# A change to a kernel

A Trainium2 kernel in raw Bass for eight cores. Each change is traced through the code before it is run; then its result is given, and at the end why.

## The inputs

From the reference program:

~~~python
kernel_name = 'mk_conv_preact_d2_conv_nhwc192_r2_f5de6b'
~~~

The reference program's inputs, by name, type and shape, before any split over the cores:

~~~text
x: float32 [16, 32, 32, 96]
L0_conv_Wq: float32 [96, 8, 32]
L0_conv_bq: float32 [8, 32]
L0_conv_Wk: float32 [98, 8, 32]
L0_conv_bk: float32 [8, 32]
L0_conv_Wv: float32 [98, 8, 32]
L0_conv_bv: float32 [8, 32]
L0_conv_Wo: float32 [8, 32, 96]
L0_conv_bo: float32 [96]
L1_conv_A: float32 [96, 96]
L1_conv_Bv: float32 [96]
L1_conv_Cv: float32 [96]
L1_conv_Dv: float32 [96]
L1_conv_res_scale: float32 [1]
~~~

## The kernel

This version passes the check below. Parts that the changes do not touch are left out, as marked.

~~~python
import concourse.bass as bass
from concourse import mybir
from contextlib import ExitStack
def after(eng, semaphore, count):
    if count > 0:
        eng.wait_ge(semaphore, count)
def scan_pieces(chunks, length, groups, ends_first):
    pieces, place, last = [], {}, length - 1
    def piece(name, powers, c0, c1, j, shift, src_j, *needs):
        place[name] = len(pieces)
        pieces.append((powers, c0, c1, j, shift, src_j, max([place[n] + 1 for n in needs], default=0)))
    def inside(c):
        return f"inside{next(n for n, (c0, c1) in enumerate(groups) if c0 <= c < c1)}.{last}"
    def end(c, powers):
        before = inside(0) if c == 1 else f"end{c - 1}"
        piece(f"end{c}", powers, c, c + 1, length - len(powers), 1, last, before, *([inside(c)] if inside(c) in place else []))
    for j in range(1, length):
        for n, (c0, c1) in enumerate(groups):
# ... lines 19 to 31 left out
def pieces_through(pieces, chunk):
    return max(n for n, p in enumerate(pieces) if p[1] <= chunk < p[2]) + 1
def conv_attention_scan(nc, ins, out, shape, heads, depth, groups):
    B, H, W, C = shape
    f32 = mybir.dt.float32
    ALU, ACT, AX = mybir.AluOpType, mybir.ActivationFunctionType, mybir.AxisListType
    P = 128
    N_TOK = H * W
    HP, WP = H + 2, W + 2
    BR, BC = 4, 8
    KR, KC = BR + 2, BC + 2
    NB, NQ, NK, KPAD = W // BC, BR * BC, KR * KC, 64
    STRIPS = H // BR
    SLOTS = B * STRIPS
    HG = heads // 2
    QC = NB * NQ
    CA = C + 3
    NSEQ = H + W + 2
    CHUNK = 4
    CHUNKS = H // CHUNK
    HALF = H // 2
    MEMBERS = C // groups
# ... lines 54 to 63 stand in the diff
    x_v = ins["x"].rearrange("b h w c -> b (h w c)").rearrange("b (p n) -> b p n", p=P)
    y_v = out.rearrange("b h w c -> b (h w c)").rearrange("b (p n) -> b p n", p=P)
    PLACES = ("early", "mid", "late", "end")
    JOBS = {(-1, n): job for n, job in enumerate([("XT", 0, 0), ("XT", 0, 1), ("G1", 0), ("K", 0, 0, 0), ("K", 0, 0, 1)])}
# ... lines 68 to 75 stand in the diff
    def done_at(job):
        return [JOBS[at] for at in ORDER].index(job) + 1
    def drains_to(job):
        return sum(drained_by_act(JOBS[at]) == drained_by_act(job) for at in ORDER[:done_at(job)])
    ctx = ExitStack()
    with ctx:
        def sb(name, dims, dt=f32):
            return ctx.enter_context(nc.sbuf_tensor(name, dims, dt))
        def pb(name, banks=1):
            return ctx.enter_context(nc.psum_tensor(name, [P, 512 * banks], f32))
        def sem(name):
            return ctx.enter_context(nc.semaphore(name))
        fixed_in = sb("fixed_in", [P, P + KPAD])
# ... lines 89 to 95 stand in the diff
        rows_in = sb("rows_in", [2, heads * depth + W + H])
        wv_rows, pos = rows_in[:, 0:heads * depth], rows_in[:, heads * depth:]
        wv_pos = sb("wv_pos", [P, 2, 2])
        drift = sb("drift", [2, C])
        lines = sb("lines", [C, W + H])
        fixed = sb("fixed", [C, N_TOK])
        powers = sb("powers", [C, 6, C])
        made_vecs = sb("made_vecs", [C, 2])
        A1, T1, A2, T2, A3, A4 = range(6)
        POWER = {1: A1, 2: A2, 3: A3, 4: A4}
        vecs = sb("vecs", [C, 5])
        bvec, cvec, dvec, res_vec, bovec = (vecs[:, n:n + 1] for n in range(5))
        drvec, minus_b = made_vecs[:, 0:1], made_vecs[:, 1:2]
        by_token = sb("by_token", [P, 2, NJ * C])
        x_cm = sb("x_cm", [C, N_TOK])
        xp = sb("xp", [CA, 2, HP * WP])
        x_res = sb("x_res", [C, 2, N_TOK])
# ... lines 113 to 122 stand in the diff
        probs = sb("probs", [P, 2, heads, KPAD])
        pt_sb = sb("pt_sb", [P, 2, HG, NB, NQ])
        o_sb = sb("o_sb", [P, 2, heads * depth])
        ot_sb = sb("ot_sb", [P, 2, 2, QC])
        x1 = sb("x1", [C, 2, N_TOK])
        STATS2 = 4
        stats2 = sb("stats2", [C, 2, STATS2, 6])
        gn2 = sb("gn2", [C, 2, 4])
        mean2 = gn2[:, :, 0:1]
        blank = sb("blank", [P, P])
# ... lines 133 to 138 left out
        direct = sb("direct", [C, 2, 2, H])
        weighed_lines = sb("weighed_lines", [C, 2, H])
        own = sb("own", [C, 2, N_TOK])
        weighed = sb("weighed", [C, 2, N_TOK])
        y_cm = sb("y_cm", [C, 2, NJ, P])
        score_ps = pb("score_ps", 2)
        score_banks = [score_ps[:, 0:512], score_ps[:, 512:1024]]
        pt_ps, op_ps, qt_ps, scan_ps, v_ps, job_ps = (pb(n) for n in ("pt_ps", "op_ps", "qt_ps", "scan_ps", "v_ps", "job_ps"))
        SCAN_BANKS = [[scan_ps], [v_ps, score_banks[0], qt_ps, score_banks[1]]]
        OUT_BANKS = [[job_ps, pt_ps], [qt_ps, op_ps]]
        LAST = SLOTS - 1
# ... lines 150 to 153 left out
        def heads_of(g):
            return slice(0, heads) if g is None else slice(HG * g, HG * g + HG)
        def pairs_of(g):
            return range(HG) if g is None else range(HG // 2 * g, HG // 2 * (g + 1))
        def scores_of(g):
            banks = score_ps[:, :].rearrange("p (r h k) -> p r h k", r=2, k=KPAD)[:, :, 0:HG, 0:NK]
# ... lines 160 to 168 left out
            return qt_ps[:, 2 * QC:4 * QC] if g is None else pt_bank(g)
        def proj_bank(s):
            return v_ps[0:C, 0:QC] if s in (LAST - 2, LAST) else op_ps[0:C, 3 * QC:4 * QC]
        NORM_ROWS = [(0, 2 * BR + 1), (2 * BR + 1, H)]
        BANK_OF = {("XT", 0, 1): score_banks[0], ("K", 0, 0, 1): pt_ps, ("K", 0, 1, 1): scan_ps} | {("K", 1, part, 1): scan_ps for part in range(len(K_ROWS[1]))}
        masked, scored, maxed, shifted, exped, recipd = (sem(n) for n in ("masked", "scored", "maxed", "shifted", "exped", "recipd"))
        ones_made = sem("ones_made")
        transposed, pt_ready, pv_done, o_ready = (sem(n) for n in ("transposed", "pt_ready", "pv_done", "o_ready"))
# ... lines 177 to 183 stand in the diff
        stats2_done, averaged2, guarded2, rstd2 = (sem(n) for n in ("stats2_done", "averaged2", "guarded2", "rstd2"))
        members_made = sem("members_made")
        g2_done = sem("g2_done")
        in_dve = [sem("in_dve0"), sem("in_dve1")]
        in_pool = [sem("in_pool0"), sem("in_pool1")]
        in_act = [sem("in_act0"), sem("in_act1")]
        scan_mm = [sem("scan_mm0"), sem("scan_mm1")]
        scan_add = [sem("scan_add0"), sem("scan_add1")]
# ... lines 192 to 209 left out
        pos_in = [sem("pos_in0"), sem("pos_in1")]
        values_zeroed, pads_zeroed, borders_zeroed = (sem(n) for n in ("values_zeroed", "pads_zeroed", "borders_zeroed"))
        blank_zeroed = sem("blank_zeroed")
        DRIFT_IN, SCAN_IN = 80, 32
        drift_done, drift_made, lines_made, fixed_made = (sem(n) for n in ("drift_done", "drift_made", "lines_made", "fixed_made"))
        dr_made = sem("dr_made")
        xp_img = [xp[:, i, :].rearrange("p (h w) -> p h w", w=WP) for i in range(2)]
        def key_part(i, part, keys):
            r0, n = K_ROWS[i][part]
            return keys.rearrange("p (r w) -> p r w", w=WP)[:, r0:r0 + n, :]
# ... lines 220 to 233 stand in the diff
            return act_drained if drained_by_act(job) else dve_drained
        def by_head(scores):
            return scores.rearrange("p (h k) -> p h k", k=KPAD)
        def pair_at(j):
            return 2 * (j % 2) + j // 2
        def columns(i, t0, t1):
            return state[:, i].rearrange("c a j n -> c (a j) n")[:, t0:t1, 0:W]
        def rows(i, t0, t1):
            return state[:, i].rearrange("c a j n -> c (a j) n")[:, t0:t1, W:W + H]
        def diagonal(i, k):
            return state[:, i].rearrange("c a j n -> c (a j) n")[:, :, W + H + k]
        POOL_CHUNKS = [[(0, 4), (4, 8)], [(0, 2), (2, 4), (4, 6)]]
        DVE_CHUNKS = (6, 8)
        POOL_ROWS = H // 2
        ALONG_CHUNKS = [[(0, 4), (4, 8)], [(0, 2), (2, 4), (4, 6), (6, 7), (7, 8)]]
        def diagonals(i):
            return state[:, i].rearrange("c a j n -> c n (a j)")[:, W + H:W + H + 2]
        LINES = [slice(0, (W + 1) * (H - 1) + 1, W + 1), slice(W - 1, (W - 1) * H + 1, W - 1)]
        SCAN_GROUPS = [(0, 3), (3, 6), (6, 8)]
        PIECES = [scan_pieces(CHUNKS, CHUNK, [(0, 4), (4, 8)], False), scan_pieces(CHUNKS, CHUNK, SCAN_GROUPS, True)]
        SCAN_FROM = SLOTS - 4
        SCAN_AT = [(SCAN_FROM, 3)] + [(s, k) for s in (SLOTS - 3, SLOTS - 2) for k in range(4)]
        TAIL_PIECES = range(len(SCAN_AT), len(PIECES[0]))
        NORM2_SLOT = STRIPS + 2
# ... lines 258 to 263 left out
        ROUNDS = [[(T1, None, A1)], [(A2, T1, A1), (T2, A1, T1)], [(A3, T1, A2), (A4, T2, A2)]]
        POWER_SLOT = 3
        block = ctx.enter_context(nc.Block())
        def chunk_rows(c0, c1):
            return slice(W * CHUNK * c0, W * CHUNK * c1)
# ... lines 269 to 272 left out
        def by_rows(ap):
            return ap.rearrange("c (h q j) -> c h q j", q=W // NJ, j=NJ)
        def y_half(i, u):
            n = NJ // 2
            return y_cm[:, i].rearrange("c j (h q) -> c h q j", q=W // NJ)[:, :, :, n * u:n * u + n]
# ... lines 278 to 281 left out
        def _(sp):
            sp.dma_start(ident, ins["constants"][:, 0:P]).then_inc(norm_in, 16)
            half = slice(NJ // 2 * C, NJ * C)
            sp.dma_start(by_token[:, 0, half], x_v[0][:, half]).then_inc(x_halves[1], 16)
            sp.dma_start(weights[:, :, :].rearrange("c k n -> c (k n)"), ins["weights"]).then_inc(weights_in, 16)
            sp.dma_start(xp[C:CA, 0, :], ins["pos_k"]).then_inc(pos_in[0], 16)
            for r in range(2):
                sp.dma_start(wv_rows[:, P * r:P * r + P].rearrange("c (g n) -> c g n", g=2), ins["rows"][:, 0:heads * depth].rearrange("c (g r n) -> c r g n", g=2, r=2)[:, r])\
                    .then_inc(drift_in, 16)
            sp.dma_start(pos, ins["rows"][:, heads * depth:]).then_inc(drift_in, 16)
            for hg in range(2):
                sp.dma_start(wo[2 * depth * hg:2 * depth * (hg + 1)], ins["wo"].rearrange("(r n) (g c) -> n g r c", r=2, g=2)[:, hg]).then_inc(drift_in, 16)
            sp.dma_start(fixed_in[:, P:], ins["constants"][:, P:]).then_inc(mask_in, 16)
            sp.dma_start(vecs[:, :], ins["vectors"]).then_inc(scan_in, 16)
# ... lines 296 to 313 stand in the diff
                    sp.wait_ge(out_copied[i], u + 1)
                    half = slice(NJ // 2 * C * u, NJ // 2 * C * (u + 1))
                    sp.dma_start(y_v[i][:, half], by_token[:, i, half]).then_inc(stored, 16)
            sp.wait_ge(stored, 16 * 4)
        @block.tensor
        def _(pe):
            def scores(s):
                i, n = divmod(s, STRIPS)
                pe.wait_ge(q_ready, s + 1)
                after(pe, masked, s)
                needed = next(p for p, (r0, rows_) in enumerate(K_ROWS[i]) if BR * n + KR <= r0 + rows_)
                for hg in range(2):
                    pe.wait_ge(drained(("K", i, needed, hg)), drains_to(("K", i, needed, hg)))
                    for r in range(2):
                        part = slice(2 * depth * r, 2 * depth * (r + 1))
                        for b in range(NB):
# ... lines 330 to 357 stand in the diff
                after(pe, pt_ready, s)
                if g == 1:
                    pe.wait_ge(drained(JOBS[ORDER[-1]]), drains_to(JOBS[ORDER[-1]]))
                for j in pairs_of(g):
                    src = probs[:, s % 2, 2 * j:2 * j + 2, :].rearrange("p h k -> p (h k)")
                    done = nc.tensor.transpose(pt_bank(g)[:, P * j:P * j + P], src, ident)
                done.then_inc(transposed, 1)
            def weighted(s, g=None):
                pe.wait_ge(v_loaded[s % VALUE_BUFS], loads_of(s))
                pe.wait_ge(pt_ready, count(s, g))
                if g is None:
                    after(pe, o_ready, s)
                    after(pe, x1_ready, s - 1)
                else:
                    pe.wait_ge(masked, count(s, g))
                for j in pairs_of(g):
                    for b in range(NB):
                        done = nc.tensor.matmul(o_bank(g)[NQ * b:NQ * b + NQ, 2 * DS * j:2 * DS * (j + 1)],
                                                pt_sb[:, s % 2, j, b, :], v_sb[:, s % VALUE_BUFS, b, :, pair_at(j), :], start=True, stop=True)
                done.then_inc(pv_done, 1)
            def turn(s, g=None):
                pe.wait_ge(o_ready, count(s, g))
                if g is None:
                    after(pe, ot_ready, s)
                    pe.wait_ge(q_ready, min(s + 4, SLOTS))
                for half in range(2) if g is None else [g]:
                    done = nc.tensor.transpose(ot_bank(g)[:, QC * half:QC * half + QC], o_sb[:, s % 2, P * half:P * half + P], ident)
                done.then_inc(turned, 1)
            def project(s):
                after(pe, x1_ready, s if s != LAST else LAST - 1)
                if s < LAST - 2:
                    pe.wait_ge(o_ready, s + 2)
                if s == LAST - 2:
                    pe.wait_ge(v_ready, len(V_SLOTS))
                if s == LAST - 1:
                    pe.wait_ge(o_ready, LAST)
                for half in range(2):
                    if half in halves(s) or half == 0:
                        pe.wait_ge(ot_ready, s + 1 + half)
                    done = nc.tensor.matmul(proj_bank(s), wo[:, half, :], ot_sb[:, s % 2, half, :],
                                            start=(half == 0), stop=(half == 1))
                done.then_inc(projected, 1)
            def group_statistics(bank, stats):
                stats = stats[:, :, :].rearrange("c k n -> c (k n)")
                n = stats.shape[1]
                for m in range(MEMBERS):
                    done = nc.tensor.matmul(bank[0:C, n * m:n * m + n], members[:, m, :], stats, start=True, stop=True)
                return done
            def run_job(job):
                bank = BANK_OF.get(job, job_ps)
                if job[0] == "XT":
                    i, u = job[1:]
                    for j in range(NJ // 2):
                        jj = u * (NJ // 2) + j
                        done = nc.tensor.transpose(bank[0:C, P * j:P * j + P], by_token[:, i, C * jj:C * jj + C], ident)
                elif job[0] == "K":
                    _, i, part, hg = job
                    done = nc.tensor.matmul(key_bank(i, part, bank), wk[:, P * hg:P * hg + P], key_part(i, part, xp[:, i, :]), start=True, stop=True)
                else:
                    done = group_statistics(bank, stats1 if job[0] == "G1" else stats2[:, job[1]])
                done.then_inc(job_done, 1)
            def job_slot(s, where):
# ... lines 420 to 433 left out
                elif job[0] == "G2":
                    pe.wait_ge(stats2_done, STATS2 * (i + 1))
                elif job[0] == "K":
                    pe.wait_ge(xp_ready, 2 * i + 2)
                run_job(job)
            def power_round(r):
# ... lines 440 to 443 left out
                for n, (_, left, right) in enumerate(ROUNDS[r]):
                    dst = scan_ps[0:C, C * n:C * n + C]
                    if left is None:
                        done = nc.tensor.transpose(dst, powers[:, right, :], ident[0:C, 0:C])
                    else:
                        done = nc.tensor.matmul(dst, powers[:, left, :], powers[:, right, :], start=True, stop=True)
                done.then_inc(power_done, 1)
            def scan_product(i, p):
# ... lines 452 to 462 left out
                after(pe, scan_add[i], max(needs, p - nb + 1))
                for j, power in enumerate(terms):
                    done = nc.tensor.matmul(scan_bank(i, p)[:, :, j, :], powers[:, POWER[power], :], state[:, i, c0 - shift:c1 - shift, src_j, :],
                                            start=True, stop=True)
                done.then_inc(scan_mm[i], 1)
            def out_transposes(i, u):
                pe.wait_ge(y_ready[i], u + 1)
                after(pe, y_pool, i * u)
                for j in range(NJ // 2):
                    done = nc.tensor.transpose(OUT_BANKS[i][u][:, C * j:C * j + C], y_cm[:, i, u * (NJ // 2) + j, :], ident[0:C, 0:C])
                done.then_inc(out_done[i], 1)
            def keep_busy(n, bank):
                for _ in range(n):
                    nc.tensor.matmul(bank[:, 0:P], blank[:, :], blank[:, :], start=True, stop=True)
# ... lines 477 to 489 left out
            for g in range(2):
                done = nc.tensor.transpose((op_ps, qt_ps)[g][:, 0:2], wv_rows[:, P * g:P * g + P], ident[0:2, 0:2])
            done.then_inc(drift_done, 1)
            keep_busy(2, pt_ps)
            pe.wait_ge(drift_made, 1)
            for g in range(2):
                done = nc.tensor.matmul(scan_ps[0:2, 0:C], wv_pos[:, g, :], wo[:, g, :], start=(g == 0), stop=(g == 1))
            done.then_inc(drift_done, 1)
            keep_busy(1, pt_ps)
            pe.wait_ge(weights_in, 16)
            pe.wait_ge(pos_in[0], 16)
            pe.wait_ge(borders_zeroed, 1)
            pe.wait_ge(xp_ready, 1)
# ... lines 503 to 508 stand in the diff
                for k in pieces_at(s, 0):
                    scan_product(0, k)
                scores(s)
                for k in pieces_at(s, 1):
                    scan_product(0, k)
                for m in pairs_at(s)[:-1]:
                    values(m)
# ... lines 516 to 521 left out
                if s + 1 < SLOTS:
# ... lines 523 to 526 left out
                job_slot(s, "early")
                job_slot(s, "mid")
# ... lines 529 to 562 left out
            keep_busy(3, job_ps)
            for p in range(len(PIECES[1])):
                scan_product(1, p)
            for u in range(2):
                out_transposes(0, u)
            keep_busy(12, scan_ps)
            for u in range(2):
# ... lines 570 to 583 stand in the diff
                nc.scalar.activation(pr, pr, ACT.Exp, scale=SCALE).then_inc(exped, 1)
            def q_copy(s):
                after(act, scored, s - 1)
# ... lines 587 to 600 stand in the diff
                act.wait_ge(transposed, count(s, g))
                j0, j1 = pairs_of(g)[0], pairs_of(g)[-1] + 1
                nc.scalar.activation(pt_sb[:, s % 2, j0:j1].rearrange("p j b q -> p (j b q)"), pt_bank(g)[:, P * j0:P * j1], ACT.Copy)\
                    .then_inc(pt_ready, 1)
            def ot_copy(s, g=None):
                after(act, projected, s - 1)
                act.wait_ge(turned, count(s, g))
                h0, h1 = (0, 2) if g is None else (g, g + 1)
                nc.scalar.activation(ot_sb[:, s % 2, h0:h1].rearrange("p g q -> p (g q)"), ot_bank(g)[:, QC * h0:QC * h1], ACT.Copy).then_inc(ot_ready, 1)
            def drain_job(job):
                bank = BANK_OF.get(job, job_ps)
                act.wait_ge(job_done, done_at(job))
                if job[0] == "XT":
                    u = job[2]
                    dst = x_cm[:, :].rearrange("c (p j) -> c p j", j=NJ)[:, :, u * (NJ // 2):(u + 1) * (NJ // 2)]
                    src = bank[0:C, :].rearrange("c (j p) -> c p j", p=P)
                    nc.scalar.activation(dst, src, ACT.Copy).then_inc(act_drained, 1)
                else:
                    _, i, part, hg = job
                    for e in range(2):
                        done = nc.scalar.activation(key_part(i, part, k_bd[:, i, hg, e, :]), key_bank(i, part, bank), ACT.Copy, scale=parity[:, e:e + 1])
                    done.then_inc(act_drained, 1)
            def job_slot(s, where):
                job = JOBS.get((s, where), ("none",))
                if job[0] not in ("XT", "K") or not drained_by_act(job):
                    return
                if job == ("XT", 1, 0):
                    act.wait_ge(xp_ready, 2)
                    act.wait_ge(res_ready, 1)
                drain_job(job)
            def scan_inputs(i, t0, t1):
                act.wait_ge(scale2, i + 1)
                tokens = x1[:, i, :].rearrange("c (h w) -> c h w", w=W)
                nc.scalar.activation(rows(i, t0, t1).rearrange("c w h -> c h w"), tokens[:, :, t0:t1], ACT.Identity, bias=b_bv[:, i, :], scale=s_bv[:, i, :])\
# ... lines 635 to 638 left out
            def weigh_down(i, c0, c1):
                act.wait_ge(scan_add[i], pieces_through(PIECES[i], c1 - 1))
                after(act, down_pool[0], i * len(POOL_CHUNKS[0]))
                dst = weighed[:, 0, chunk_rows(c0, c1)].rearrange("c (h w) -> c h w", w=W)
                nc.scalar.activation(dst, down(i, c0, c1), ACT.Copy, scale=cvec).then_inc(down_weighed[i], 1)
            def weigh_along(i, c0, c1):
                act.wait_ge(scan_add[i], len(PIECES[i]) if c1 == CHUNKS else pieces_through(PIECES[i], c1 - 1))
                after(act, y_ready[0], 2 * i)
                dst = weighed[:, 1, :].rearrange("c (h w) -> c w h", w=W)[:, CHUNK * c0:CHUNK * c1, :]
                nc.scalar.activation(dst, rows(i, CHUNK * c0, CHUNK * c1), ACT.Copy, scale=cvec).then_inc(along_weighed[i], 1)
            def out_copy(i, u):
                act.wait_ge(out_done[i], u + 1)
                n = NJ // 2 * C
                nc.scalar.activation(by_token[:, i, u * n:u * n + n], OUT_BANKS[i][u][:, 0:n], ACT.Copy).then_inc(out_copied[i], 1)
            half = slice(0, NJ // 2 * C)
# ... lines 654 to 658 left out
            act.wait_ge(drift_done, 1)
            for g in range(2):
                done = nc.scalar.activation(wv_pos[:, g, :], (op_ps, qt_ps)[g][:, 0:2], ACT.Copy)
            done.then_inc(drift_made, 1)
            act.wait_ge(drift_done, 2)
            nc.scalar.activation(drift[:, :], scan_ps[0:2, 0:C], ACT.Copy, scale=-1.0).then_inc(drift_made, 1)
            act.wait_ge(pos_in[0], 16)
            act.wait_ge(borders_zeroed, 1)
# ... lines 667 to 682 stand in the diff
                    scan_inputs(0, 0, HALF)
                    scan_inputs(0, HALF, H)
                for m in pairs_at(s)[:-1]:
                    v_copy(m)
                if s + 1 < SLOTS:
                    q_copy(s + 1)
                job_slot(s, "early")
                job_slot(s, "mid")
# ... lines 691 to 710 left out
            nc.scalar.activation(weighed_lines[:, :, :], diagonals(0), ACT.Copy, scale=cvec).then_inc(line_terms[0], 1)
# ... lines 712 to 716 left out
            for n, chunks in enumerate(POOL_CHUNKS[1]):
# ... lines 718 to 726 left out
        def _(dve):
            def add_mask(s, g=None):
                after(dve, transposed, s - 1)
                dve.wait_ge(scored, s + 1)
                nc.vector.tensor_tensor(by_bank(probs[:, s % 2, heads_of(g), 0:NK], g), scores_of(g), by_bank(mask[:, heads_of(g)], g), ALU.add)\
                    .then_inc(masked, 1)
            def maxima(s, g=None):
                dve.wait_ge(masked, count(s, g))
                after(dve, shifted, s - 1)
                nc.vector.tensor_reduce(mx[:, s % 2, heads_of(g)], probs[:, s % 2, heads_of(g), 0:NK], AX.X, ALU.max).then_inc(maxed, 1)
            def normalize_heads(s, g=None):
                order = "p (h d) -> p h d"
                by_heads = o_bank(g)[:, 0:heads * DS].rearrange(order, d=DS)[:, heads_of(g)]
                dve.wait_ge(pv_done, count(s, g))
                nc.vector.reciprocal(rsum[:, s % 2, heads_of(g)].unsqueeze(2), by_heads[:, :, depth:DS]).then_inc(recipd, 1)
                after(dve, turned, s - 1)
                dve.wait_ge(recipd, count(s, g))
                o_heads = by_heads[:, :, 0:depth]
                nc.vector.tensor_tensor(o_sb[:, s % 2, :].rearrange(order, d=depth)[:, heads_of(g)], o_heads,
                                        rsum[:, s % 2, heads_of(g)].unsqueeze(2).broadcast_to(list(o_heads.shape)), ALU.mult).then_inc(o_ready, 1)
            def add_residual(s):
                i, n = divmod(s, STRIPS)
# ... lines 749 to 751 left out
                part = slice(BR * W * n, BR * W * (n + 1))
                order = "c (r b k) -> c b r k"
                nc.vector.tensor_tensor(x1[:, i, part].rearrange(order, b=NB, k=BC),
                                        proj_bank(s).rearrange("c (b r k) -> c b r k", b=NB, k=BC),
                                        x_res[:, i, part].rearrange(order, b=NB, k=BC), ALU.add).then_inc(x1_ready, 1)
            def moments2(i, k):
                n = N_TOK // STATS2
                dve.wait_ge(x1_ready, STRIPS * i + (k + 1) * STRIPS // STATS2)
                nc.vector.bn_stats(stats2[:, i, k, :], x1[:, i, n * k:n * k + n]).then_inc(stats2_done, 1)
            def group_moments(gn, bank, parts, averaged, made):
                nc.vector.bn_aggr(gn[:, 0:2], bank[0:C, 0:MEMBERS * parts * 6]).then_inc(averaged[0], 1)
                dve.wait_ge(*averaged)
                nc.vector.tensor_scalar(gn[:, 2:3], gn[:, 1:2], EPS, None, ALU.add).then_inc(made, 1)
            def normalize(i, part):
                r0, r1 = NORM_ROWS[part]
                dve.wait_ge(rstd1, i + 1)
                nc.vector.tensor_scalar(xp_img[i][0:C, 1 + r0:1 + r1, 1:W + 1], x_cm[:, W * r0:W * r1].rearrange("c (h w) -> c h w", w=W),
                                        gn1[:, 0:1], gn1[:, 3:4], ALU.subtract, ALU.mult).then_inc(xp_ready, 1)
            def drain_keys(job):
                _, i, part, hg = job
                bank = BANK_OF.get(job, job_ps)
                dve.wait_ge(job_done, done_at(job))
                r0, n = K_ROWS[i][part]
                dst = k_bd[:, i, hg, :, WP * r0:WP * (r0 + n)]
                nc.vector.tensor_tensor(dst, bank[:, 0:WP * n].unsqueeze(1).broadcast_to([P, 2, WP * n]),
                                        parity[:, :].unsqueeze(2).broadcast_to([P, 2, WP * n]), ALU.mult).then_inc(dve_drained, 1)
            def job_slot(s, where):
                job = JOBS.get((s, where), ("none",))
                if job[0] == "K" and not drained_by_act(job):
                    drain_keys(job)
                elif job[0] in ("G1", "G2"):
                    dve.wait_ge(job_done, done_at(job))
                    gn, parts, made = (gn1, 2, guarded1) if job[0] == "G1" else (gn2[:, job[1], :], STATS2, guarded2)
                    group_moments(gn, job_ps, parts, (dve_drained, drains_to(job)), made)
# ... lines 786 to 792 left out
            def scan_inputs(i, t0, t1):
                dve.wait_ge(scale2, i + 1)
                tokens = x1[:, i, :].rearrange("c (h w) -> c h w", w=W)
                nc.vector.tensor_scalar(columns(i, t0, t1), tokens[:, t0:t1], mean2[:, i, :], s_bv[:, i, :], ALU.subtract, ALU.mult)\
                    .then_inc(in_dve[i], 1)
            def scan_sum(i, p):
                dve.wait_ge(scan_mm[i], p + 1)
                terms, c0, c1, j = PIECES[i][p][:4]
                dst = state[:, i, c0:c1, j:j + len(terms), :]
                nc.vector.tensor_tensor(dst, dst, scan_bank(i, p), ALU.add).then_inc(scan_add[i], 1)
# ... lines 803 to 810 left out
            def add_lines():
# ... lines 812 to 814 left out
                for k, line in enumerate(LINES):
                    nc.vector.tensor_tensor(own[:, 1, line], own[:, 1, line], direct[:, 1, k, :], ALU.add).then_inc(lines_added[1], 1)
            def add_down(i, c0, c1):
                dve.wait_ge(scan_add[i], pieces_through(PIECES[i], c1 - 1))
                dve.wait_ge(own_ready[i], 1)
                part = own[:, i, chunk_rows(c0, c1)].rearrange("c (h w) -> c h w", w=W)
                nc.vector.scalar_tensor_tensor(part, down(i, c0, c1), cvec, part, ALU.mult, ALU.add).then_inc(down_dve, 1)
            def finish(u):
                dve.wait_ge(lines_added[1], 2)
                dve.wait_ge(along_weighed[1], len(ALONG_CHUNKS[1]) - 1 + u)
                part = slice(0, H if u == 0 else POOL_ROWS)
                nc.vector.tensor_tensor(y_half(1, u)[:, part], half_of(weighed[:, 1, :], u)[:, part], half_of(own[:, 1, :], u)[:, part], ALU.add)\
                    .then_inc(y_ready[1], 1)
            def power_copy(r):
                dve.wait_ge(power_done, r + 1)
                first, n = ROUNDS[r][0][0], len(ROUNDS[r])
                assert [x[0] for x in ROUNDS[r]] == list(range(first, first + n))
                nc.vector.tensor_copy(powers[:, first:first + n, :].rearrange("c k n -> c (k n)"), scan_ps[0:C, 0:C * n]).then_inc(power_made, 1)
            nc.vector.memset(blank[:, :], 0.0).then_inc(blank_zeroed, 1)
            dve.wait_ge(norm_in, 16)
            nc.vector.tensor_reduce(parity[:, :], ident.rearrange("p (a e d) -> p e a d", e=2, d=depth), AX.XY, ALU.add).then_inc(parity_made, 1)
            of_group = ident[0:C, 0:C].rearrange("p (g m) -> p m g", m=MEMBERS).unsqueeze(3)
            nc.vector.tensor_copy(members[:, :, :].rearrange("p m (g k) -> p m g k", k=MEMBERS),
                                  of_group.broadcast_to([C, MEMBERS, groups, MEMBERS])).then_inc(members_made, 1)
            for u, bank in enumerate((job_ps, score_banks[0])):
                dve.wait_ge(job_done, u + 1)
                nc.vector.bn_stats(stats1[:, u, :], bank[0:C, :]).then_inc(stats1_done, 1)
            dve.wait_ge(act_drained, drains_to(("XT", 0, 1)))
            dve.wait_ge(job_done, done_at(("G1", 0)))
            group_moments(gn1, job_ps, 2, (dve_drained, drains_to(("G1", 0))), guarded1)
            dve.wait_ge(borders_zeroed, 1)
            normalize(0, 0)
            normalize(0, 1)
# ... lines 848 to 853 stand in the diff
                if s in (4, 5):
                    u = s - 4
                    dve.wait_ge(act_drained, drains_to(("XT", 1, u)))
                    nc.vector.bn_stats(stats1[:, u, :], x_cm[:, :].rearrange("c (p j) -> c p j", j=NJ)[:, :, NJ // 2 * u:NJ // 2 * (u + 1)])\
                        .then_inc(stats1_done, 1)
                if s == 6:
                    dve.wait_ge(borders_zeroed, 2)
# ... lines 861 to 870 left out
                if s == SCAN_FROM:
                    scan_inputs(0, 0, HALF)
                    scan_inputs(0, HALF, H)
# ... lines 874 to 882 left out
                job_slot(s, "early")
                job_slot(s, "mid")
# ... lines 885 to 911 left out
            for n, (c0, c1) in enumerate(SCAN_GROUPS):
# ... lines 913 to 928 left out
        def _(pool):
            def shift(s, g=None):
                pool.wait_ge(maxed, count(s, g))
                scores = probs[:, s % 2, heads_of(g), 0:NK]
                nc.gpsimd.tensor_tensor(scores, scores, mx[:, s % 2, heads_of(g)].unsqueeze(2).broadcast_to(list(scores.shape)), ALU.subtract)\
# ... lines 934 to 936 left out
            def add_down(i, n):
                part = chunk_rows(*POOL_CHUNKS[i][n])
                pool.wait_ge(own_ready[i], 1)
                pool.wait_ge(down_weighed[i], n + 1)
                nc.gpsimd.tensor_tensor(own[:, i, part], own[:, i, part], weighed[:, 0, part], ALU.add).then_inc(down_pool[i], 1)
            def scan_inputs(i):
                pool.wait_ge(scale2, i + 1)
                for k, line in enumerate(LINES[:2 - i]):
                    nc.gpsimd.tensor_scalar(diagonal(i, k), x1[:, i, line], mean2[:, i, :], s_bv[:, i, :], ALU.subtract, ALU.mult)\
                        .then_inc(in_pool[i], 1)
            def own_lines(i):
                pool.wait_ge(scale2, i + 1)
                for k, line in enumerate(LINES):
                    nc.gpsimd.tensor_scalar(direct[:, i, k, :], x1[:, i, line], mean2[:, i, :], s_dr[:, i, :], ALU.subtract, ALU.mult)\
                        .then_inc(line_terms[i], 1)
            def add_lines(source):
                for k, line in enumerate(LINES):
# ... lines 954 to 959 left out
                if i == 1:
                    pool.wait_ge(act_drained, drains_to(("XT", 1, 1)))
                nc.gpsimd.tensor_tensor(x_res[:, i, :], x_cm[:, :], fixed[:, :], ALU.add).then_inc(res_ready, 1)
            nc.gpsimd.memset(minus_half[:, :], -0.5).then_inc(pads_zeroed, 1)
            nc.gpsimd.memset(probs[:, :, :, :], 0.0).then_inc(pads_zeroed, 1)
            nc.gpsimd.memset(xp[0:C, 0, :], 0.0).then_inc(borders_zeroed, 1)
            pool.wait_ge(pads_zeroed, PADS)
# ... lines 967 to 972 stand in the diff
            pool.wait_ge(lines_made, 1)
            of_columns, of_rows = lines[:, 0:W].unsqueeze(1), lines[:, W:W + H].unsqueeze(2)
            nc.gpsimd.tensor_tensor(fixed[:, :].rearrange("c (h w) -> c h w", w=W), of_columns.broadcast_to([C, H, W]),
                                    of_rows.broadcast_to([C, H, W]), ALU.add).then_inc(fixed_made, 1)
            pool.wait_ge(fixed_made, 1)
            for s in range(1, SLOTS):
                for g in halves(s):
# ... lines 980 to 1013 left out
            part = slice(POOL_ROWS, H)
            nc.gpsimd.tensor_tensor(y_half(1, 1)[:, part], half_of(weighed[:, 1, :], 1)[:, part], half_of(own[:, 1, :], 1)[:, part], ALU.add)\
                .then_inc(y_pool, 1)
CORES, GROUPS = 8, 32
def shape_constants(h, w):
# ... lines 1019 to 1023 left out
    mask = _np.full((br * bc, pad), -1e30)
    mask[:, :kr * kc] = _np.where(near.reshape(br * bc, kr * kc), 0, -1e30)
# ... lines 1026 to 1029 left out
    constants = _np.concatenate([_np.eye(128), _np.tile(mask, (w // bc, 1))], axis=1)
    f = lambda v: _np.ascontiguousarray(v, dtype=_np.float32)
    return {"pos_k": f(pos_k.reshape(3, -1)), "pos_q": f(pos_q), "constants": f(constants)}
def kernel(**inputs):
# ... lines 1034 to 1039 left out
    b, h, w, c = given["x"].shape
    heads, depth = given["L0_conv_bq"].shape
    hd = heads * depth
# ... lines 1043 to 1046 left out
    wv, wo = given["L0_conv_Wv"].reshape(-1, hd), given["L0_conv_Wo"].reshape(2, hd // 2, c)
    vectors = [given["L1_conv_Bv"], given["L1_conv_Cv"], given["L1_conv_Dv"], _np.repeat(given["L1_conv_res_scale"], c), given["L0_conv_bo"]]
    shared = {
        "constants": constants["constants"], "pos_k": constants["pos_k"],
        "weights": _np.concatenate([rows_of("k", 0), rows_of("q", 2), rows_of("v", 0)], axis=1),
        "rows": _np.concatenate([wv[c:c + 2], constants["pos_q"]], axis=1),
# ... lines 1053 to 1058 left out
    args = {n.removeprefix("in_"): nc.dram_tensor(n, a.shape, _mybir.dt.from_np(a.dtype), kind="ExternalInput").ap() for n, a in shards[0].items()}
    out = nc.dram_tensor("out_0", (per, h, w, c), _mybir.dt.float32, kind="ExternalOutput").ap()
    conv_attention_scan(nc, args, out, (per, h, w, c), heads, depth, GROUPS)
    r = _run(nc, shards, core_ids=list(range(CORES)))
    return _np.concatenate([r.results[core]["out_0"] for core in range(CORES)], axis=0)
~~~

## The check

Each version is built for the chip and then run in the instruction-level simulator with its race detector on. The run must end, and the outputs must be finite and agree with the reference within bounds. A version can fail by a data race, a semaphore race, a deadlock, NaN or inf, wrong values, a read of memory that it has not written, or a refusal by the build. The simulator fills memory that was never written with NaN and refuses most reads of bytes that still belong to an earlier tile.

## Change 1, to the kernel above

~~~diff
--- before.py
+++ after.py
@@ -54,10 +54,9 @@
     NJ = N_TOK // P
     K_ROWS = [[(0, 6), (6, 8), (14, 10), (24, 10)], [(0, 10), (10, 12), (22, 12)]]
     VALUE_BUFS = 3
-    V_ROWS, V_PAIRS = [(0, 12), (12, 24), (24, HP)], NB // 2
-    V_KEYS = KC * max(r1 - r0 for r0, r1 in V_ROWS)
-    WIN_SLOTS = [-1, 0, 3, 7, 8, 10]
-    V_SLOTS = [0, 1, 1, 2, 4, 5, 7, 8, 9, 10, 11, 12]
+    V_PAIRS = STRIPS // 2
+    V_SLOTS = [0, 1, 2, 5, 8, 9, 10, 12]
+    V_STORES = 4
     EPS, SCALE = 1e-5, float(depth) ** -0.5
     PADS = 2
     assert B == 2 and STRIPS == 8 and H == W
@@ -68,8 +67,8 @@
     JOBS |= {(0, "early"): ("K", 0, 1, 0), (0, "mid"): ("K", 0, 1, 1), (1, "mid"): ("K", 0, 2, 0), (2, "early"): ("K", 0, 2, 1),
              (2, "end"): ("XT", 1, 0), (3, "early"): ("XT", 1, 1), (3, "late"): ("K", 0, 3, 0), (4, "early"): ("K", 0, 3, 1),
              (5, "mid"): ("G1", 1), (7, "early"): ("K", 1, 0, 0), (7, "mid"): ("K", 1, 0, 1),
-             (8, "early"): ("K", 1, 1, 0), (8, "mid"): ("K", 1, 1, 1), (10, "early"): ("K", 1, 2, 0), (10, "mid"): ("K", 1, 2, 1),
-             (11, "early"): ("G2", 0)}
+             (8, "early"): ("K", 1, 1, 0), (9, "early"): ("K", 1, 1, 1), (10, "early"): ("K", 1, 2, 0),
+             (11, "early"): ("G2", 0), (11, "mid"): ("K", 1, 2, 1)}
     ORDER = sorted(JOBS, key=lambda at: (at[0], PLACES.index(at[1]) if at[0] >= 0 else at[1]))
     def drained_by_act(job):
         return job[0] == "XT" or (job[0] == "K" and job[3] == 0)
@@ -89,7 +88,8 @@
         ident = fixed_in[:, 0:P]
         members = sb("members", [C, MEMBERS, C])
         parity = sb("parity", [P, 2])
-        mask = fixed_in[:, P:P + NK].unsqueeze(1).broadcast_to([P, heads, NK])
+        by_column = sb("by_column", [P, NK])
+        mask = by_column[:, :].unsqueeze(1).broadcast_to([P, heads, NK])
         weights = sb("weights", [CA, 3, heads * depth])
         wk, wq, wv = (weights[:, n, :] for n in range(3))
         wo = sb("wo", [P, 2, C])
@@ -113,10 +113,11 @@
         k_bd = sb("k_bd", [P, 2, 2, 2, HP * WP])
         stats1 = sb("stats1", [C, 2, 6])
         gn1 = sb("gn1", [C, 4])
-        xw = sb("xw", [CA, 2, NB, V_KEYS])
         q_sb = sb("q_sb", [P, 2, 2, QC])
         DS = depth + 1
-        v_tok = sb("v_tok", [P, 2, NB, 2, HG, DS])
+        v_tok = sb("v_tok", [P, 2, 2, 2, HG, DS])
+        v_edge = sb("v_edge", [2 * W + HP, 2, 2, HG, DS])
+        v_windows = nc.dram_tensor("v_windows", (B, STRIPS, WP, KR, 2 * HG * DS), f32, kind="Internal").ap()
         v_sb = sb("v_sb", [P, VALUE_BUFS, NB, 2, HG, DS])
         mx = sb("mx", [P, 2, heads])
         rsum = sb("rsum", [P, 2, heads])
@@ -177,7 +178,10 @@
         turned, ot_ready = sem("turned"), sem("ot_ready")
         projected, x1_ready, q_done, q_ready = (sem(n) for n in ("projected", "x1_ready", "q_done", "q_ready"))
         v_done, v_ready = sem("v_done"), sem("v_ready")
-        win_ready = sem("win_ready")
+        mask_made = sem("mask_made")
+        edge_done, edge_ready = sem("edge_done"), sem("edge_ready")
+        v_stored = [sem("v_stored0"), sem("v_stored1")]
+        edges_stored = [sem("edges_stored0"), sem("edges_stored1")]
         v_loaded = [sem(f"v_loaded{n}") for n in range(VALUE_BUFS)]
         xp_ready, res_ready, scale2 = (sem(n) for n in ("xp_ready", "res_ready", "scale2"))
         stats1_done, guarded1, rstd1 = (sem(n) for n in ("stats1_done", "guarded1", "rstd1"))
@@ -220,14 +224,10 @@
         def key_bank(i, part, bank):
             n = K_ROWS[i][part][1]
             return bank[:, 0:n * WP].rearrange("p (r w) -> p r w", w=WP)
-        def value_parts(s):
-            i, n = divmod(s, STRIPS)
-            parts = [(len(V_ROWS) * i + g, max(r0, BR * n), min(r1, BR * n + KR)) for g, (r0, r1) in enumerate(V_ROWS)]
-            return [p for p in parts if p[1] < p[2]]
+        def stored_pairs(i, n):
+            return range(V_PAIRS * i + max(n - 1, 0) // 2, V_PAIRS * i + min(n + 1, STRIPS - 1) // 2 + 1)
         def loads_of(s):
-            return 16 * sum(2 * len(value_parts(n)) for n in range(s % VALUE_BUFS, s + 1, VALUE_BUFS))
-        def groups_at(slot):
-            return [g for g in range(len(WIN_SLOTS)) if WIN_SLOTS[g] == slot]
+            return 16 * 2 * (s // VALUE_BUFS + 1)
         def pairs_at(slot):
             return [m for m in range(len(V_SLOTS)) if V_SLOTS[m] == slot]
         def drained(job):
@@ -296,18 +296,44 @@
             sp.dma_start(powers[:, A1, :], ins["A"]).then_inc(scan_in, 16)
             sp.dma_start(by_token[:, 1, :], x_v[1]).then_inc(x_loaded, 16)
             sp.dma_start(xp[C:CA, 1, :], ins["pos_k"]).then_inc(pos_in[1], 16)
+            def store_values(m):
+                i, t = m // V_PAIRS, 2 * (m % V_PAIRS)
+                sp.wait_ge(v_ready, m + 1)
+                tokens = v_tok[:, m % 2].rearrange("k t e j d -> k t (e j d)")
+                for n in range(2):
+                    sp.dma_start(v_windows[i, t + n, 1:1 + W, 1:1 + BR, :].rearrange("c r n -> r c n"), tokens[:, n]).then_inc(v_stored[m % 2], 16)
+                above, below = slice(max(t - 1, 0), t + 1), slice(t + 1, min(t + 3, STRIPS))
+                sp.dma_start(v_windows[i, above, 1:1 + W, KR - 1, :].rearrange("n c x -> c n x"), tokens[0:W, above.start + 1 - t:2]).then_inc(v_stored[m % 2], 16)
+                sp.dma_start(v_windows[i, below, 1:1 + W, 0, :].rearrange("n c x -> c n x"), tokens[P - W:P, 0:below.stop - t - 1]).then_inc(v_stored[m % 2], 16)
+            def store_edges(i):
+                sp.wait_ge(edge_ready, 2)
+                edge = v_edge[:, :].rearrange("k t e j d -> k t (e j d)")
+                sp.dma_start(v_windows[i, 0, 1:1 + W, 0, :], edge[0:W, 0]).then_inc(edges_stored[i], 16)
+                sp.dma_start(v_windows[i, STRIPS - 1, 1:1 + W, KR - 1, :], edge[W:2 * W, 0]).then_inc(edges_stored[i], 16)
+                for column, k0, side in ((0, 2 * W, 0), (WP - 1, 0, 1)):
+                    sp.dma_start(v_windows[i, :, column, 1:1 + BR, :], edge[k0 + 1:k0 + 1 + H, side]).then_inc(edges_stored[i], 16)
+                    sp.dma_start(v_windows[i, :, column, 0, :], edge[k0:k0 + H:BR, side]).then_inc(edges_stored[i], 16)
+                    sp.dma_start(v_windows[i, :, column, KR - 1, :], edge[k0 + BR + 1:k0 + HP:BR, side]).then_inc(edges_stored[i], 16)
             def load_values(s):
+                i, n = divmod(s, STRIPS)
                 after(sp, pv_done, s - VALUE_BUFS + 1)
-                for g, r0, r1 in value_parts(s):
-                    sp.wait_ge(v_ready, V_PAIRS * (g + 1))
-                    n, first = divmod(s, STRIPS)[1], V_ROWS[g % len(V_ROWS)][0]
-                    dst, src = KC * (r0 - BR * n), KC * (r0 - first)
-                    for e in range(2):
-                        sp.dma_start(v_sb[KPAD * e + dst:KPAD * e + dst + KC * (r1 - r0), s % VALUE_BUFS, :, e].rearrange("k b j d -> k b (j d)"),
-                                     v_tok[src:src + KC * (r1 - r0), g % 2, :, e].rearrange("k b j d -> k b (j d)")).then_inc(v_loaded[s % VALUE_BUFS], 16)
+                sp.wait_ge(edges_stored[i], 16 * 8)
+                for m in stored_pairs(i, n):
+                    sp.wait_ge(v_stored[m % 2], 16 * V_STORES * (m // 2 + 1))
+                first = v_windows[i, n, 0:1, 0:1, 0:1]
+                for e in range(2):
+                    keys = bass.AP(tensor=first.tensor, offset=first.offset + HG * DS * e, ap=[[2 * HG * DS, NK], [BC * KR * 2 * HG * DS, NB], [1, HG * DS]])
+                    sp.dma_start(v_sb[KPAD * e:KPAD * e + NK, s % VALUE_BUFS, :, e].rearrange("k b j d -> k b (j d)"), keys).then_inc(v_loaded[s % VALUE_BUFS], 16)
+            sp.wait_ge(ones_made, 2)
+            store_edges(0)
+            store_values(0)
             sp.wait_ge(values_zeroed, 1)
-            sp.wait_ge(ones_made, 1)
             for s in range(SLOTS):
+                if s == 2:
+                    store_edges(1)
+                for m in range(1, len(V_SLOTS)):
+                    if s == min(n for n in range(SLOTS) if m in stored_pairs(*divmod(n, STRIPS))):
+                        store_values(m)
                 load_values(s)
             for i in range(2):
                 for u in range(2):
@@ -330,28 +356,38 @@
                             keys = k_bd[part, i, hg].rearrange("p h (r w) -> p h r w", w=WP)
                             keys = keys[:, :, BR * n:BR * n + KR, BC * b:BC * b + KC]
                             dst = score_banks[r][NQ * b:NQ * b + NQ, 2 * KPAD * hg:2 * KPAD * (hg + 1)]
-                            dst = by_head(dst)[:, :, 0:NK].rearrange("p h (r w) -> p h r w", w=KC)
-                            done = nc.tensor.matmul(dst, q_sb[part, s % 2, hg, NQ * b:NQ * b + NQ], keys, start=True, stop=True)
+                            dst = by_head(dst)[:, :, 0:NK].rearrange("p h (w r) -> p h w r", r=KR)
+                            done = nc.tensor.matmul(dst, q_sb[part, s % 2, hg, NQ * b:NQ * b + NQ], keys.rearrange("p h r w -> p h w r"), start=True, stop=True)
                 done.then_inc(scored, 1)
             def queries(s):
                 i, n = divmod(s, STRIPS)
                 after(pe, ot_ready, s - 3)
                 pe.wait_ge(xp_ready, 2 * i + (1 if n < 2 else 2))
+                if n == 0:
+                    pe.wait_ge(pos_in[i], 16)
+                    pe.wait_ge(borders_zeroed, i + 1)
                 src = xp_img[i][:, 1 + BR * n:1 + BR * n + BR, 1:W + 1].rearrange("p r (b c) -> p b r c", c=BC)
                 for hg in range(2):
                     dst = qt_ps[:, QC * hg:QC * hg + QC].rearrange("p (b r c) -> p b r c", b=NB, c=BC)
                     done = nc.tensor.matmul(dst, wq[:, P * hg:P * hg + P], src, start=True, stop=True)
                 done.then_inc(q_done, 1)
+            def values_of(tokens, k0, t):
+                k1 = k0 + tokens.shape[1]
+                dst = v_ps[k0:k1, heads * depth * t:heads * depth * (t + 1)].rearrange("k (e j d) -> k e j d", e=2, d=depth)
+                return nc.tensor.matmul(dst, tokens, wv.rearrange("c (j e d) -> c e j d", e=2, d=depth), start=True, stop=True)
+            def edge_values():
+                values_of(xp_img[0][:, 0, 1:1 + W], 0, 0)
+                values_of(xp_img[0][:, HP - 1, 1:1 + W], W, 0)
+                values_of(xp_img[0][:, :, 0], 2 * W, 0)
+                values_of(xp_img[0][:, :, WP - 1], 0, 1).then_inc(edge_done, 1)
             def values(m):
-                g, pair = divmod(m, V_PAIRS)
-                i, part = divmod(g, len(V_ROWS))
-                r0, r1 = V_ROWS[part]
+                i, t = m // V_PAIRS, 2 * (m % V_PAIRS)
                 after(pe, v_ready, m)
-                pe.wait_ge(win_ready, g + 1)
-                for t in range(2):
-                    dst = v_ps[0:KC * (r1 - r0), heads * depth * t:heads * depth * (t + 1)].rearrange("k (e j d) -> k e j d", e=2, d=depth)
-                    done = nc.tensor.matmul(dst, xw[:, g % 2, 2 * pair + t, 0:KC * (r1 - r0)], wv.rearrange("c (j e d) -> c e j d", e=2, d=depth),
-                                            start=True, stop=True)
+                pe.wait_ge(edge_ready, 2)
+                pe.wait_ge(xp_ready, 2 * i + (1 if t == 0 else 2))
+                for n in range(2):
+                    for r in range(BR):
+                        done = values_of(xp_img[i][:, 1 + BR * (t + n) + r, 1:1 + W], W * r, n)
                 done.then_inc(v_done, 1)
             def transposes(s, g=None):
                 pe.wait_ge(exped, count(s, g))
@@ -503,6 +539,7 @@
             run_job(("K", 0, 0, 0))
             queries(0)
             run_job(("K", 0, 0, 1))
+            edge_values()
             pe.wait_ge(drift_made, 2)
             nc.tensor.matmul(op_ps[0:C, 0:W + H], drift[:, :], pos[:, :], start=True, stop=True).then_inc(drift_done, 1)
             for s in range(SLOTS):
@@ -570,14 +607,11 @@
                 out_transposes(1, u)
         @block.scalar
         def _(act):
-            def windows(g):
-                i, part = divmod(g, len(V_ROWS))
-                r0, r1 = V_ROWS[part]
-                act.wait_ge(xp_ready, 2 * i + 2)
-                after(act, v_done, V_PAIRS * (g - 1))
-                first = xp_img[i][:, r0:r1, 0:KC]
-                src = bass.AP(tensor=first.tensor, offset=first.offset, ap=[first.ap[0], [BC, NB], [WP, r1 - r0], [1, KC]])
-                nc.scalar.activation(xw[:, g % 2, :, 0:KC * (r1 - r0)].rearrange("p b (r w) -> p b r w", w=KC), src, ACT.Copy).then_inc(win_ready, 1)
+            def edge_copy():
+                act.wait_ge(edge_done, 1)
+                for t, n in enumerate((2 * W + HP, HP)):
+                    nc.scalar.activation(v_edge[0:n, t].rearrange("k e j d -> k (e j) d")[:, :, 0:depth],
+                                         v_ps[0:n, heads * depth * t:heads * depth * (t + 1)].rearrange("k (h d) -> k h d", d=depth), ACT.Copy).then_inc(edge_ready, 1)
             def exps(s, g=None):
                 act.wait_ge(shifted, count(s, g))
                 pr = probs[:, s % 2, heads_of(g), 0:NK]
@@ -587,14 +621,9 @@
                 act.wait_ge(q_done, s + 1)
                 nc.scalar.activation(q_sb[:, s % 2].rearrange("p g q -> p (g q)"), qt_ps[:, 0:2 * QC], ACT.Copy).then_inc(q_ready, 1)
             def v_copy(m):
-                g, pair = divmod(m, V_PAIRS)
-                n = KC * (V_ROWS[g % len(V_ROWS)][1] - V_ROWS[g % len(V_ROWS)][0])
-                readers = [s for s in range(SLOTS) if g - 2 in [part[0] for part in value_parts(s)]]
-                for s in readers[-VALUE_BUFS:]:
-                    act.wait_ge(v_loaded[s % VALUE_BUFS], loads_of(s))
+                after(act, v_stored[m % 2], 16 * V_STORES * (m // 2))
                 act.wait_ge(v_done, m + 1)
-                nc.scalar.activation(v_tok[0:n, g % 2, 2 * pair:2 * pair + 2].rearrange("k b e j d -> k (b e j) d")[:, :, 0:depth],
-                                     v_ps[0:n, :].rearrange("k (h d) -> k h d", d=depth), ACT.Copy)\
+                nc.scalar.activation(v_tok[:, m % 2].rearrange("k t e j d -> k (t e j) d")[:, :, 0:depth], v_ps[:, :].rearrange("k (h d) -> k h d", d=depth), ACT.Copy)\
                     .then_inc(v_ready, 1)
             def pt_copy(s, g=None):
                 after(act, pv_done, s - 1)
@@ -667,16 +696,12 @@
             act.wait_ge(parity_made, 1)
             drain_job(("K", 0, 0, 0))
             q_copy(0)
-            windows(0)
-            act.wait_ge(pos_in[1], 16)
-            act.wait_ge(borders_zeroed, 2)
+            edge_copy()
             act.wait_ge(scan_in, SCAN_IN)
             act.wait_ge(drift_done, 3)
             nc.scalar.activation(lines[:, 0:W], op_ps[0:C, 0:W], ACT.Identity, bias=bovec)
             nc.scalar.activation(lines[:, W:W + H], op_ps[0:C, W:W + H], ACT.Copy).then_inc(lines_made, 1)
             for s in range(SLOTS):
-                for g in groups_at(s):
-                    windows(g)
                 if s >= 3:
                     ot_copy(s - 3)
                 if s == SCAN_FROM:
@@ -848,6 +873,8 @@
             dve.wait_ge(parity_made, 1)
             drain_keys(("K", 0, 0, 1))
             dve.wait_ge(mask_in, 16)
+            nc.vector.tensor_copy(by_column[:, :].rearrange("p (w r) -> p w r", r=KR), fixed_in[:, P:P + NK].rearrange("p (r w) -> p w r", w=KC)).then_inc(mask_made, 1)
+            dve.wait_ge(mask_made, 1)
             for s in range(SLOTS):
                 for p in pieces_at(s, 0):
                     scan_sum(0, p)
@@ -967,6 +994,7 @@
             pool.wait_ge(guarded1, 1)
             inverse_root(gn1, rstd1)
             nc.gpsimd.memset(xp[0:C, 1, :], 0.0).then_inc(borders_zeroed, 1)
+            nc.gpsimd.memset(v_edge[:, :, :, :, depth:DS], 1.0).then_inc(ones_made, 1)
             nc.gpsimd.memset(v_tok[:, :, :, :, :, depth:DS], 1.0).then_inc(ones_made, 1)
             nc.gpsimd.memset(v_sb[:, :, :, :, :, :], 0.0).then_inc(values_zeroed, 1)
             shift(0)
~~~

### Trace

**Step 1. Hunks.**
- Constants: V_ROWS, V_KEYS and WIN_SLOTS go; V_PAIRS=4, V_SLOTS has 8 entries, V_STORES=4.
- JOBS: K(1,1,1) goes to (9,early), K(1,2,1) to (11,mid).
- by_column replaces the mask view. xw is removed, v_tok reshaped, v_edge and DRAM v_windows added.
- Semaphores: win_ready out; mask_made, edge_done, edge_ready, v_stored[2], edges_stored[2] in.
- stored_pairs and loads_of replace value_parts.
- SP: store_values, store_edges, new load_values.
- PE: scores in (w r) order, waits in queries, edge_values, new values.
- ACT: windows removed, edge_copy added, v_copy waits changed, two startup waits removed.
- DVE: by_column copy. Pool: memset of v_edge's ones.

**Step 2. Sizes.** H=W=32, HP=WP=34, NB=4, NK=60, QC=128. The score layout (four heads per bank) gives heads=8, depth=32, DS=33. A row of v_windows holds 2*4*33=264 floats. xw (about 3840 B) goes and v_tok halves to 4224 B, against 2112+240 B added, so space falls.

**Step 3. Key order.** by_column is filled with `(w r)` viewed as w, r from `(r w)`, so the mask follows. DVE waits mask_in, then mask_made 1 before the first add. In load_values partition k steps 264 floats over a [column, row] layout, so k=6w+r. Block b steps 10-wide windows by BC*KR*264, eight columns. The order agrees on all three sides. The last block ends at column 33, row 5, exactly the end of the window.

**Step 4. Edge values.** Do four matmuls cover what edge_copy reads? They write v_ps 0:32, 32:64 and 64:98 at t=0, and 0:34 at t=1. The copies read 0:98 at t=0 and 0:34 at t=1, all written. All use K=CA from partition 0, so no different row tiles meet in the bank. Only the last increments edge_done; the Trainium skill's TensorE page says matmuls finish in program order. Each is start and stop, so a bit clear by a neighbour loses no sum.

The column read spans padded rows 0 to 33 while normalize(0,1) may still write. That write covers columns 1:33 only and rows 0:C; the reads are columns 0 and 33. Bytes are disjoint. Border rows come from memset and pos_in[0], both waited before the first K job. Image 1 has the same border: zero channels plus the same pos_k, so one v_edge serves both.

**Step 5. v_ps hand-over.** values(m) has `pe.wait_ge(edge_ready, 2)` and `after(pe, v_ready, m)`. PE therefore never writes while ACT reads. project(LAST-2) waits v_ready 8, the new length. Per pair, r=0..3 writes partitions 32r and n=0,1 columns 256n: all 128x512 is written before v_copy.

**Step 6. Window coverage.** store_values for t=0: interior rows 1..4 of windows 0 and 1; above=0:1 takes tokens 1:2 (first row of strip 1 is row 5 of window 0); below=1:3 takes tokens 0:2. For t=2: above=1:3, tokens 0:2. For t=6: below=7:8, tokens 0:1. Four DMAs each, 64 counts. store_edges: row 0 of window 0, row 5 of window 7, and for each outer column rows 1..4 (partitions k0+1..k0+32), row 0 (k0+4n) and row 5 (k0+5..k0+33 by 4, eight entries). Eight DMAs give 128, matching `16 * 8`. No cell is left unwritten.

**Step 7. Are the DMA shapes legal?** Destination [4,32,264] meets source [128,264], and [8,4,264] meets [32,264]. Counts agree and partitions stay in dim 0 on the SBUF side. A step of four partitions also sits in dim 0. The skill's DMA page describes DRAM transfers whose two sides split dims differently, and picks engines from each side's own slowest dim. Whether the builder checks shape equality is not stated; this remains a risk of refusal.

**Step 8. Store and load ordering.** stored_pairs: n=0 gives {0}; n=1 {0,1}; n=3 {1,2}; n=7 {3}. These match the strips n-1..n+1. Could counts from pair m+2 satisfy the wait for m? v_copy(m+2) waits v_stored[m%2] at 64*(m//2+1), and its store waits v_ready m+3, so increments never mix. The same wait closes reuse of v_tok. v_loaded: two DMAs per load, 32*(s//3+1); load s waits pv_done s-2, whose product waited for load s-3.

**Step 9. Initialisation.** ones_made reaches 2 only after both Pool memsets; SP waits 2 before any store. The memsets touch d=32, the copies d 0:32, disjoint. values_zeroed is waited before the first load.

**Step 10. Deadlock.** SP stores m=1 at s=1, m=2 at 3, m=3 at 5, then 8, 9, 11, 13. PE makes them in slots 1, 2, 5, 8, 9, 10, 12, never later than the load's slot. v_copy(4) in slot 8 waits for store 2, issued at SP s=3, which needs pv_done 0 from load 2. v_copy(7) in slot 12 waits for store 5 at SP s=9, after load 8 with pv_done 6. No cycle, provided weighted(s) follows the values of slot s; those slot lines are partly left out.

**Step 11. Removed ACT waits.** pos_in[1] and borders_zeroed 2 used to be covered through ACT. queries(8) now waits both. K(1,0,0) in slot 7 and values(4) in slot 8 need them too. On PE, the `if s + 1 < SLOTS:` block precedes `job_slot(s, "early")`, and ACT has q_copy(s+1) before its job slot, so queries(8) most likely precedes K(1,0,0). The body itself is left out. values(4) waits xp_ready 3, covering padded rows 1..9, while strips 0 and 1 need 1..8. DVE waits borders_zeroed 2 at s=6 before image 1's normalisation.

**Step 12. Moved jobs.** scores(10) needs part 1, made in slots 8 and 9; scores(12) ends at row 22, still part 1; scores(13) needs part 2, made in 10 and 11. K(1,2,1) uses scan_ps in slot 11. The first scan product is at slot 12 and needs DVE's scan_inputs, queued behind that drain. ORDER[-1] is now K(1,2,1), DVE-drained after G2, so the g==1 wait still covers job_ps. PE's own drain waits in job_slot are left out.

**Step 13. Weighing.** No fault was found. The riskiest new access is the load from v_windows, closed by `sp.wait_ge(v_stored[m % 2], 16 * V_STORES * (m // 2 + 1))` with edges_stored at 128. What remains is a builder check on unequal DMA shapes, then pos_in[1] before K(1,0,0). The forecast is a pass.

Verdict before the run: it passes the check (chance of passing: 77 in 100).

### Result

The version passed the check.

## Why change 1 passed

A near version failed with a semaphore race:

~~~text
SemaphoreRace: The program ends on core 0 but no engine of the core is ordered after these semaphore increments. Wait for each on core 0 before the program ends (a plain Pool drain also waits for Pool's own DMAs):
  semaphore $188 pos_in1: SP (I-65) (incremented it to 16)
~~~

From that version to this one:

~~~diff
--- before.py
+++ after.py
@@ -364,4 +364,7 @@
                 after(pe, ot_ready, s - 3)
                 pe.wait_ge(xp_ready, 2 * i + (1 if n < 2 else 2))
+                if n == 0:
+                    pe.wait_ge(pos_in[i], 16)
+                    pe.wait_ge(borders_zeroed, i + 1)
                 src = xp_img[i][:, 1 + BR * n:1 + BR * n + BR, 1:W + 1].rearrange("p r (b c) -> p b r c", c=BC)
                 for hg in range(2):
~~~

The change deletes ACT's startup `act.wait_ge(pos_in[1], 16)` and `act.wait_ge(borders_zeroed, 2)`. The new edge values and edge copies read image 0 only, so it is easy to miss that the deleted line was the wait that ordered SP's load `sp.dma_start(xp[C:CA, 1, :], ins["pos_k"]).then_inc(pos_in[1], 16)`. PE's printed startup wait names `pos_in[0]` alone.

The near version lacked the three lines in `queries`, and the checker reported that no engine was ordered after `pos_in1` reaching 16 by the end of the program. The rule comes from the message: an increment such as this one, of SP's DMA, must be waited for on its core before the program ends.

This version adds `if n == 0: pe.wait_ge(pos_in[i], 16)`. For s=8, `divmod(8, 8)` gives i=1, n=0, so PE waits for `pos_in[1]`. The companion `borders_zeroed, i + 1` asks for 2.

The same wait orders a real read. The queries, keys and values of image 1 take all CA rows of `xp`, positions included. Without it, as in the near version, no engine waits for `pos_in[1]`. The message shown names only the semaphore and reports no data race.

On a chip. No chip run of this version is shown, and a pass in the simulator leaves that open.

The trace in hindsight. The forecast was right. Step 11 decided it: it listed the two waits removed from ACT and the new ones in `queries(8)`. It treated them as ordering of data and did not say that `pos_in[1]` would otherwise have no waiter at the end of the program, which is the fault the near version shows. The result settles the doubt of step 7, since the build took the DMAs with unequal shapes, and that of step 10 about deadlock. Steps 10, 11 and 12 rested partly on left-out slot lines.

To carry over. When a change removes a wait on a DMA's semaphore, list that semaphore's remaining waits for each index: some engine must still be ordered after the full count before the program ends, and the first read of the loaded bytes must be ordered after the load.
